# A change to a kernel

A Trainium2 kernel in raw Bass. Each change is traced through the code before it is run; then its result is given, and at the end why.

## The inputs

From the reference program:

~~~python
kernel_name = 'mk_conv_preact_d1_conv_nchw256_20b66c'
_drawn_inputs = setup_inputs
def setup_inputs(seed: int = 0):
    np.random.seed(seed)
    _w = jnp.asarray
    def _rec_inputs():
        import jax
        import jax.numpy as jnp
        _gk = jax.random.key(seed)
        x = -2.928e-05 + 0.1 * jax.random.normal(jax.random.fold_in(_gk, 1), (4, 256, 64, 64), jnp.float32)
        return x
    x = _rec_inputs()
    def _L0_conv_setup():
        import jax, jax.numpy as jnp
        import numpy as np
        B, C, H, W = (4, 256, 64, 64)
        CI = C // 2
        EPS = 1e-05
        key = jax.random.key(seed)
        ks = jax.random.split(key, 3)
        return {'x': jax.random.normal(ks[0], (B, C, H, W), dtype=jnp.float32) * 0.1, 'g_w': jax.random.normal(ks[1], (CI, C), dtype=jnp.float32) * 0.05, 'g_b': jnp.zeros((CI,), dtype=jnp.float32), 'W_w': jax.random.normal(ks[2], (C, CI), dtype=jnp.float32) * 0.05, 'W_b': jnp.zeros((C,), dtype=jnp.float32), 'gamma': jnp.ones((C,), dtype=jnp.float32), 'beta': jnp.zeros((C,), dtype=jnp.float32)}
    _L0_conv_all = _L0_conv_setup()
    _L0_conv_in = {k: v for k, v in _L0_conv_all.items() if k in ('g_w', 'g_b', 'W_w', 'W_b', 'gamma', 'beta', )}
    del _L0_conv_all
    return {
        "x": x,
        "L0_conv_g_w": _L0_conv_in["g_w"],
        "L0_conv_g_b": _L0_conv_in["g_b"],
        "L0_conv_W_w": _L0_conv_in["W_w"],
        "L0_conv_W_b": _L0_conv_in["W_b"],
        "L0_conv_gamma": _L0_conv_in["gamma"],
        "L0_conv_beta": _L0_conv_in["beta"],
    }
def setup_inputs(seed=0):
    import zlib
    import numpy as np
    out = dict(_drawn_inputs(seed))
    spreads = {'L0_conv_g_b': (0.0, 0.1),
     'L0_conv_W_b': (0.0, 0.1),
     'L0_conv_gamma': (1.0, 0.2),
     'L0_conv_beta': (0.0, 0.1)}
    factors = {}
    for name, (base, spread) in spreads.items():
        noise = np.random.default_rng([zlib.crc32(name.encode()), seed]).standard_normal(out[name].shape)
        drawn = base * np.exp(spread * noise) if base else spread * noise
        out[name] = jnp.asarray(drawn.astype(out[name].dtype))
    for name, factor in factors.items():
        out[name] = (out[name] * factor).astype(out[name].dtype)
    return out
~~~

## The kernel

This version passes the check below. Parts that the changes do not touch are left out, as marked.

~~~python
from contextlib import ExitStack
import concourse.bass as bass
from concourse import mybir
F32 = mybir.dt.float32
F32R = mybir.dt.float32r
ALU = mybir.AluOpType
ACT = mybir.ActivationFunctionType
AX = mybir.AxisListType
P = 128
B, C, N = 4, 256, 4096
CI = 128
K = C // P
W = 512
NB = N // W
T = W // P
TPB = NB * T
TILES = NB * TPB
X_CUTS = 2
GROUP = 8
GN_EPS, BN_EPS = 1e-5, 1e-5
SLOTS = 8
LBUFS = 5
HIS, LOS = 3, 2
LAG = 2
HEAD = 12
def pair(i, j):
    return i * NB - i * (i + 1) // 2 + (j - i - 1)
PAIRS = NB * (NB - 1) // 2
CHUNKS = [(j, c) for j in range(NB) for c in range(j, NB)]
CHUNK_NO = {jc: u for u, jc in enumerate(CHUNKS)}
SLOT = [0, 1, 2, 3, 4, 5, 6, 7,
        0, 1, 2, 3, 4, 5, 6,
        7, 0, 1, 2, 3, 4,
        5, 6, 7, 0, 1,
        2, 3, 4, 5,
        6, 7, 1,
        3, 2,
        3]
BEFORE = {u: max((v for v in range(u) if SLOT[v] == SLOT[u]), default=None) for u in range(len(CHUNKS))}
PRODUCTS = [(j, c, t) for j, c in CHUNKS for t in range(T)]
PRODUCT_NO = {jct: s for s, jct in enumerate(PRODUCTS)}
NPROD = len(PRODUCTS)
NLEFT = PAIRS * T
def plan_tiles(j):
    nr, nl = T * (NB - j), T * j
    end = 1 if j < NB - 1 else 0.12
    right = [(end * q / (nr - 1), j + q // T, q % T) for q in range(nr)]
    left = [(0.05 + 0.85 * (q + 0.5) / nl, q // T, q % T) for q in range(nl)]
    return [(c, r) for _, c, r in sorted(right + left)]
ORDER = [plan_tiles(j) for j in range(NB)]
def tile(p):
    j, i = divmod(p, TPB)
    c, r = ORDER[j][i]
    return j, c, r, c < j
LEFT = [p for p in range(TILES) if tile(p)[3]]
RIGHT = [p for p in range(TILES) if not tile(p)[3]]
LEFT_NO = {p: w for w, p in enumerate(LEFT)}
RIGHT_NO = {p: n for n, p in enumerate(RIGHT)}
LEFT_OF = {j: [w for w, p in enumerate(LEFT) if p // TPB == j] for j in range(1, NB)}
PE_SUMS = (NB - 2, NB - 1)
ADDED = [w for w, p in enumerate(LEFT) if p // TPB not in PE_SUMS]
NADD = len(ADDED)
HI_BUF = [p % HIS for p in range(TILES - 1)] + [1]
HI_BEFORE = [max(q for q in range(p - 2 * HIS, p) if HI_BUF[q % TILES] == HI_BUF[p]) for p in range(TILES)]
ADDS_AT = [[w for w in ADDED if min(LEFT[w] + 1, (LEFT[w] // TPB + 1) * TPB - 1) == p] for p in range(TILES)]
IN_PSUM = [p for p in range(TILES) if not tile(p)[3] or p // TPB in PE_SUMS]
PSUM_NO = {p: n for n, p in enumerate(IN_PSUM)}
def last_use(u):
    j, c = CHUNKS[u]
    return j * TPB + ORDER[j].index((c, T - 1))
def plan_products():
    at = {}
    for j in range(1, NB):
        n = T * (NB - j)
        steps = range((j - 1) * TPB, (j - 1) * TPB + 25)
        where = [s for s in steps if not tile(s)[3]]
        more = [s for s in steps if tile(s)[3]]
        lack = n - len(where)
        if lack > 0:
            where = sorted(where + [more[q * len(more) // lack] if more else steps[-1] for q in range(lack)])
        for q in range(n):
            c, t = j + q // T, q % T
            u = CHUNK_NO[j, c]
            step = where[q * len(where) // n]
            if BEFORE[u] is not None:
                step = max(step, last_use(BEFORE[u]) + 1 + (t // 2 if j == 1 else t))
            at[j, c, t] = min(step, j * TPB - 1)
    return at
PRODUCT_STEP = plan_products()
PRODUCTS_AT = [[x for x in PRODUCTS if PRODUCT_STEP.get(x) == s] for s in range(TILES)]
TAKE_STEP = {x: max(s, min(s + 1, x[0] * TPB - 3)) for x, s in PRODUCT_STEP.items()}
TAKES_AT = [[x for x in PRODUCTS if TAKE_STEP.get(x) == s] for s in range(TILES)]
COLS_STEP = {j: max(TAKE_STEP[x] for x in PRODUCTS if x[0] == j) for j in range(1, NB)}
ROWS_STEP = {j: min(COLS_STEP[j] + 1, j * TPB - 1) for j in range(1, NB)}
FIRST_EXP = -5
def plan_exps():
    at = {}
    for j, c in CHUNKS:
        merged = COLS_STEP[j] + 2 if j else 0
        for t in range(T):
            step = j * TPB + ORDER[j].index((c, 0)) - 7 + t
            at[j, c, t] = max(step, min(merged, j * TPB - LAG - 1)) if j else max(step, FIRST_EXP)
    return at
EXP_STEP = plan_exps()
assert all(s < j * TPB - LAG for j, s in COLS_STEP.items())
EXPS_AT = {s: [x for x in PRODUCTS if EXP_STEP[x] == s] for s in range(FIRST_EXP, TILES)}
EXP_NO = {x: n for n, x in enumerate(x for s in range(FIRST_EXP, TILES) for x in EXPS_AT[s])}
LAST_EXP = {j: max(EXP_NO[x] for x in EXP_NO if x[0] == j) for j in range(NB)}
SPILLS = {k: [u for u, (j, c) in enumerate(CHUNKS) if c > j and SLOT[u] == k] for k in range(SLOTS)}
LAST_IN_SLOT = {k: max(u for u in range(len(CHUNKS)) if SLOT[u] == k) for k in range(SLOTS)}
X_AT = (NB - 2) * TPB
STATS_AT = X_AT + 10
GROUP_AT = STATS_AT + NB
XN_AT = GROUP_AT + 4
NEXT_AT = XN_AT + 4
NEXT_PRODUCTS = {NEXT_AT + q: x for q, x in enumerate(PRODUCTS[:T * NB])}
assert max(NEXT_PRODUCTS) + 1 < TILES + FIRST_EXP
SPARE_FROM, SPARE_TO = last_use(LAST_IN_SLOT[0]) + 1, NEXT_AT
def plan_buffers():
    free = [0] * LBUFS + [SPARE_FROM] * T
    held = [None] * (LBUFS + T)
    buf, before, step = [], [], []
    for w, p in enumerate(LEFT):
        spare = p - 9 >= SPARE_FROM and p < SPARE_TO
        k = min(range(LBUFS + (T if spare else 0)), key=lambda k: (free[k], k))
        buf.append(k)
        before.append(held[k])
        step.append(max(p - 9, free[k]))
        held[k] = w
        free[k] = p + (-1 if w >= NADD else 2)
    return buf, before, step
LEFT_BUF, LEFT_BEFORE, LOAD_STEP = plan_buffers()
LOADS = {k: [w for w in range(NLEFT) if LEFT_BUF[w] == k] for k in range(LBUFS + T)}
SLOT_USE = [last_use(LAST_IN_SLOT[k]) for k in range(SLOTS)]
SLOT_USE[0] = max(LEFT[w] for w in range(NLEFT) if LEFT_BUF[w] >= LBUFS)
assert all(EXP_STEP[tile(LEFT[w])[1], tile(LEFT[w])[0], 0] < LEFT[LEFT_BEFORE[w]] - LAG
           for w in range(NLEFT) if LEFT_BEFORE[w] is not None)
SPILLS_AT = {}
for _u, (_j, _c) in enumerate(CHUNKS):
    if _c > _j:
        SPILLS_AT.setdefault(TAKE_STEP.get((_j, _c, T - 1), -1), []).append(_u)
INVERT_AT, TAKE_AT, SCALE_AT, WY_AT = 0, 1, 2, (5, 9)
G_AT = {T * (c - 1) - 1: c for c in range(2, NB)}
NEXT_G_AT = {TILES - 16 + 4 * c: c for c in range(2)}
assert all(s > p for s, c in NEXT_G_AT.items() for p in range(TILES) if tile(p)[1] <= c)
MAXROW_AT = {min(max(ROWS_STEP[j] + 2, LEFT[LEFT_OF[j - 1][-1]] - 1 if j > 1 else 0), LEFT[LEFT_OF[j][0]] - LAG - 1): j
             for j in range(1, NB)}
AHEAD = {s: min(w for w, p in enumerate(LEFT) if p > s + 6) for s in range(GROUP_AT + 2, max(NEXT_G_AT) + 1)}
FQ = 4
FW = N // FQ
PIECES = [(b, q) for b in range(B) for q in range(FQ)]
FIN_AT = {X_AT + 2 + 3 * q: (True, 2, q) for q in range(FQ)}
LAST_PRODUCT = max(max(PRODUCT_STEP.values()), SLOT_USE[0], SLOT_USE[1])
FIN_ORDER = [(True, q // FQ, q % FQ) for q in range(2 * FQ)] + [(False, q // FQ, q % FQ) for q in range(2 * FQ)]
FIN_AT |= {LAST_PRODUCT + 2 + 5 * n // 2: piece for n, piece in enumerate(FIN_ORDER)}
assert min(s for s, piece in FIN_AT.items() if piece[:2] == (False, 1)) > max(SLOT_USE[2], SLOT_USE[3]) + 1
assert max(FIN_AT) < TILES
def plan_shared(more):
    order = []
# ... lines 160 to 175 left out
SHARED = {more: plan_shared(more) for more in (False, True)}
LAST_HEAD_G = max(c for s, c in G_AT.items() if s < HEAD)
def nonlocal_block(nc, x, wg, bg, ww, vec, out):
    spill = nc.dram_tensor("spill", [PAIRS, P, T, W], F32, kind="Internal").ap()
    yd = nc.dram_tensor("yd", [B, CI, N], F32, kind="Internal").ap()
    xd = x.rearrange("b (k p) n -> b p k n", p=P)
    outd = out.rearrange("b (k p) n -> b p k n", p=P)
    with ExitStack() as ctx:
        def sb(name, shape, dt=F32):
            return ctx.enter_context(nc.sbuf_tensor(name, shape, dt))
        def psum(name, shape):
            return ctx.enter_context(nc.psum_tensor(name, shape, F32))
        def sem(name):
            return ctx.enter_context(nc.semaphore(name))
        with ExitStack() as scope:
            def scoped(name, shape):
                return scope.enter_context(nc.sbuf_tensor(name, shape, F32R))
# ... lines 193 to 200 left out
        ring = sb("ring", [P, SLOTS, T, W])
# ... lines 202 to 232 left out
        rsum = sb("rsum", [P, 2, T, NB])
        lsum = sb("lsum", [P, T])
# ... lines 235 to 239 left out
        bank = psum("bank", [P, 8, W])
# ... lines 241 to 252 left out
        gn_own = sem("gn_own")
        gn_in = sem("gn_in")
        gn_avg = sem("gn_avg")
# ... lines 256 to 273 left out
        loaded = [sem(f"loaded{k}") for k in range(LBUFS + T)]
        left_sub = sem("left_sub")
        left_exp = sem("left_exp")
        right_exp = sem("right_exp")
# ... lines 278 to 282 left out
        right_summed = sem("right_summed")
# ... lines 284 to 292 left out
        wy_counted = sem("wy_counted")
        bn_own = sem("bn_own")
        bn_var = sem("bn_var")
        bn_rstd = sem("bn_rstd")
        bn_ready = sem("bn_ready")
        fin_x = [sem(f"fin_x{b}") for b in range(B - 1)]
        fin_x_last = [sem(f"fin_x_last{q}") for q in range(FQ)]
        fin_y = [sem(f"fin_y{b}") for b in range(B)]
        fin_wy = sem("fin_wy")
        fin_scaled = sem("fin_scaled")
        fin_added = sem("fin_added")
        fin_out_first = [sem(f"fin_out_first{q}") for q in range(FQ)]
        fin_out = sem("fin_out")
        block = ctx.enter_context(nc.Block())
        def spill_count(n, u):
            mine = SPILLS[SLOT[u]]
            return n * (16 * len(mine)) + 16 * (mine.index(u) + 1)
        def left_at(w):
            k = LEFT_BUF[w]
            return lbuf[:, k, :] if k < LBUFS else ring[:, 0, k - LBUFS, :]
        def whole(p):
            return pps[:, PSUM_NO[p] % 2, :] if p in PSUM_NO else left_at(LEFT_NO[p])
        @block.sync
        def _(sp):
            def load_x(n, q):
                k, cut = divmod(q, X_CUTS)
                cols = slice(cut * (N // X_CUTS), (cut + 1) * (N // X_CUTS))
                sp.dma_start(xraw[:, k, cols], xd[bass.ds(n, 1), :, k, cols].rearrange("b p n -> p (b n)")
                             ).then_inc(x_in[q], 16)
            def send(n, u):
                sp.wait_ge(f_taken, n * NPROD + PRODUCT_NO[(*CHUNKS[u], T - 1)] + 1)
                sp.dma_start(spill[pair(*CHUNKS[u])], ring[:, SLOT[u], :, :]).then_inc(spilled[SLOT[u]], 16)
            def load_left(b, w):
                j, i, r, _ = tile(LEFT[w])
                v = LEFT_BEFORE[w]
                if v is None and LEFT_BUF[w] < LBUFS:
                    sp.wait_ge(spilled[SLOT[CHUNK_NO[i, j]]], spill_count(b, CHUNK_NO[i, j]))
                elif v is None:
                    sp.wait_ge(tile_used, b * TILES + SPARE_FROM)
                elif v < NADD:
                    sp.wait_ge(left_added, b * NADD + v + 1)
                else:
                    sp.wait_ge(left_exp, b * NLEFT + v + 1)
                sp.dma_start(left_at(w), spill[pair(i, j), :, r, :]).then_inc(loaded[LEFT_BUF[w]], 16)
            def store_y(b, j):
                sp.wait_ge(y_made, b * NB + j + 1)
                sp.dma_start(yd[bass.ds(b, 1), :, j * W:(j + 1) * W].rearrange("b p w -> p (b w)"), yn[:, :]
                             ).then_inc(y_stored, 16)
            def load_final(is_x, b, q):
                cols = slice(q * FW, (q + 1) * FW)
                if is_x:
                    sp.dma_start(fx[b][:, :, cols], xd[b, :, :, cols]
                                 ).then_inc(fin_x[b] if b < B - 1 else fin_x_last[q], 16)
                else:
                    sp.dma_start(fy[b][:, cols], yd[b, :, cols]).then_inc(fin_y[b], 16)
            def step(b, s, more, tail=False):
                if more and s == X_AT:
                    sp.wait_ge(tile_used, b * TILES + max(SLOT_USE[k] for k in range(SLOTS // 2, SLOTS)) + 1)
                    for q in range(K * X_CUTS):
                        load_x(b + 1, q)
# ... lines 353 to 365 left out
                if not more and s in FIN_AT:
                    is_x, n, q = FIN_AT[s]
                    if q == 0:
                        use = {(True, 2): SLOT_USE[4:8], (False, 0): SLOT_USE[0:2], (False, 1): SLOT_USE[2:4]}
                        if (is_x, n) in use:
                            sp.wait_ge(tile_used, b * TILES + max(use[is_x, n]) + 1)
                        if is_x and n == 0:
                            sp.wait_ge(f_made, B * NPROD)
                        if not is_x and n == 0:
                            sp.wait_ge(y_stored, (B - 1) * (16 * NB))
# ... lines 376 to 400 left out
            for f, (b, q) in enumerate(PIECES):
                cols = slice(q * FW, (q + 1) * FW)
                sp.wait_ge(fin_added, f + 1)
                sp.dma_start(outd[b, :, :, cols], fx[b][:, :, cols]
                             ).then_inc(fin_out if b > 0 else fin_out_first[q], 16)
                if b == 1:
                    sp.wait_ge(fin_out_first[q], 16)
# ... lines 408 to 410 left out
        def _(pool):
            def rstd(n):
                pool.wait_ge(gn_var, n + 1)
                nc.gpsimd.tensor_tensor(gst[:, 3, :], gst[:, 2, :], neghalf[:, :], ALU.pow).then_inc(gn_rstd, 1)
            def make_xl(n, c):
                cols = slice(c * W, (c + 1) * W)
                pool.wait_ge(xh_made, n * NB + c + 1)
                nc.gpsimd.tensor_tensor(xl[:, :, cols], xraw[:, :, cols], xh[:, :, cols].bitcast(F32),
                                        ALU.subtract).then_inc(xl_made, 1)
            def make_gl(b, c):
                pool.wait_ge(gh_made, b * NB + c + 1)
                nc.gpsimd.tensor_tensor(gl[:, c, :, :], lacc[:, :].rearrange("p (t c) -> p t c", t=T),
                                        gh[:, c, :, :].bitcast(F32), ALU.subtract).then_inc(gl_made, 1)
            def image(b, more):
                for c in range(len(NEXT_G_AT), NB):
                    make_gl(b, c)
                for w in range(NLEFT):
                    if more and w == AHEAD[GROUP_AT + 2]:
                        rstd(b + 1)
                    for c in range(NB):
                        if more and w == AHEAD[XN_AT + c]:
                            make_xl(b + 1, c)
                    for s, c in NEXT_G_AT.items():
                        if more and w == AHEAD[s]:
                            make_gl(b + 1, c)
                    j = tile(LEFT[w])[0]
                    if w == LEFT_OF[j][0]:
                        pool.wait_ge(maxrow_made, b * (NB - 1) + j)
                    mine = LOADS[LEFT_BUF[w]]
                    pool.wait_ge(loaded[LEFT_BUF[w]], b * (16 * len(mine)) + 16 * (mine.index(w) + 1))
                    nc.gpsimd.tensor_tensor(left_at(w), left_at(w), maxrow[:, :],
                                            ALU.subtract).then_inc(left_sub, 1)
            nc.gpsimd.memset(neghalf[:, :], -0.5)
            nc.gpsimd.memset(ones[:, :], 1.0)
            nc.gpsimd.memset(onesr[:, :].bitcast(F32), 1.0)
            nc.gpsimd.memset(ident[:, :], 0.0)
            nc.gpsimd.memset(gavg[:, :], 1.0 / GROUP).then_inc(zeroed, 1)
            pool.wait_ge(zeroed, 1)
            nc.gpsimd.affine_select(out=ident[:, :], in_=ident[:, :], compare_op=ALU.not_equal, fill=1.0, base=0,
                                    pattern=[[-1, P]], channel_multiplier=1)
            gv = gavg[:, :].rearrange("p (g c) -> p g c", c=GROUP)
            nc.gpsimd.affine_select(out=gv, in_=gv, compare_op=ALU.is_ge, fill=0.0, base=0,
                                    pattern=[[-GROUP, P // GROUP], [0, GROUP]], channel_multiplier=1).then_inc(zeroed, 1)
            pool.wait_ge(zeroed, 2)
            nc.gpsimd.affine_select(out=gv, in_=gv, compare_op=ALU.is_ge, fill=0.0, base=GROUP - 1,
                                    pattern=[[GROUP, P // GROUP], [0, GROUP]], channel_multiplier=-1
                                    ).then_inc(consts_made, 1)
            rstd(0)
            for c in range(NB):
                make_xl(0, c)
            for c in NEXT_G_AT.values():
                make_gl(0, c)
            with pool.Fori(0, B - 1) as b:
                image(b, True)
            image(B - 1, False)
            pool.wait_ge(bn_var, 1)
            nc.gpsimd.tensor_tensor(bnp[:, 0, :], bnp[:, 0, :], neghalf[:, :], ALU.pow).then_inc(bn_rstd, 1)
        @block.scalar
        def _(act):
            def make_xh(n, c):
                act.wait_ge(xn_made, n * NB + c + 1)
                nc.scalar.copy(xh[:, :, c * W:(c + 1) * W], xraw[:, :, c * W:(c + 1) * W]).then_inc(xh_made, 1)
            def make_gh(b, c, first=False):
                if c in NEXT_G_AT.values() and not first:
                    act.wait_ge(tile_used, (b - 1) * TILES + max(p for p in range(TILES) if tile(p)[1] == c) + 1)
                act.wait_ge(g_added, b * NB + c + 1)
                nc.scalar.copy(gh[:, c, :, :], lacc[:, :].rearrange("p (t c) -> p t c", t=T)).then_inc(gh_made, 1)
            def exp_right(b, j, c, t):
                u = CHUNK_NO[j, c]
                if t == 0:
                    act.wait_ge(max_made, b * NB + j + 1)
                    if c > j:
                        act.wait_ge(spilled[SLOT[u]], spill_count(b, u))
                nc.scalar.activation(ring[:, SLOT[u], t, :], ring[:, SLOT[u], t, :], ACT.Exp,
                                     bias=nmax[:, j % 2, t:t + 1], accum_out=rsum[:, j % 2, t, c:c + 1]
                                     ).then_inc(right_exp, 1)
            def take_maxrow(b, j):
                act.wait_ge(rows_made, b * (NB - 1) + j)
                if j > 1:
                    act.wait_ge(left_sub, b * NLEFT + LEFT_OF[j][0])
                nc.scalar.copy(maxrow[:, :], sps).then_inc(maxrow_made, 1)
            def exp_left(b, p):
                w = LEFT_NO[p]
                act.wait_ge(left_sub, b * NLEFT + w + 1)
                if p in PSUM_NO:
                    act.wait_ge(lo_made, b * TILES + IN_PSUM[PSUM_NO[p] - 2] + 1)
                nc.scalar.activation(whole(p), left_at(w), ACT.Exp).then_inc(left_exp, 1)
            def split_hi(b, p, first=False):
                if tile(p)[3]:
                    act.wait_ge(left_exp, b * NLEFT + LEFT_NO[p] + 1)
                else:
                    act.wait_ge(turned, b * (TILES - NLEFT) + RIGHT_NO[p] + 1)
                if HI_BEFORE[p] >= 0 or not first:
                    act.wait_ge(tile_used, b * TILES + HI_BEFORE[p] + 1)
                nc.scalar.copy(phi[:, HI_BUF[p], :], whole(p)).then_inc(hi_made, 1)
            def take_sums(b, j):
                act.wait_ge(tile_used, b * TILES + LEFT[LEFT_OF[j][-1]] + 1)
                nc.scalar.copy(lacc[0:1, :], lps[0:1, :]).then_inc(row_taken, 1)
            def take_inverse(b, j):
                act.wait_ge(inverse_spread, b * NB + j + 1)
                if j > 0:
                    act.wait_ge(wy_made, b * (K * NB) + K * j)
                    act.wait_ge(y_stored, b * (16 * NB) + 16 * j)
                nc.scalar.copy(yn[:, :], lps).then_inc(inverse_taken, 1)
            def step(b, s, more, tail=False, first=False):
                j, i = divmod(s, TPB)
                if tail and s == 0:
# ... lines 518 to 582 left out
        def _(dve):
            def count_x(n, i):
                k, c = divmod(2 * i, NB)
                if c % (NB // X_CUTS) == 0:
                    dve.wait_ge(x_in[k * X_CUTS + c // (NB // X_CUTS)], n * 16 + 16)
                for cc in (c, c + 1):
                    last = nc.vector.bn_stats(bst[:, k, cc, :], xraw[:, k, cc * W:(cc + 1) * W])
                last.then_inc(counted, 1)
            def group(n, stage):
# ... lines 592 to 597 left out
                elif stage == 1:
                    dve.wait_ge(gn_avg, n * 2 + 1)
                    nc.vector.tensor_copy(gst[:, 0, :], sps[:, 0:K]).then_inc(gn_own, 1)
                    dve.wait_ge(gn_own, n * 3 + 1)
                    nc.vector.tensor_tensor(gst[:, 1, :], mv[:, :, 0], gst[:, 0, :], ALU.subtract).then_inc(gn_own, 1)
                    dve.wait_ge(gn_own, n * 3 + 2)
                    nc.vector.tensor_tensor(gst[:, 1, :], gst[:, 1, :], gst[:, 1, :], ALU.mult).then_inc(gn_own, 1)
                    dve.wait_ge(gn_own, n * 3 + 3)
                    nc.vector.tensor_tensor(gst[:, 1, :], gst[:, 1, :], mv[:, :, 1], ALU.add).then_inc(gn_in, 1)
                elif stage == 2:
                    dve.wait_ge(gn_avg, n * 2 + 2)
                    nc.vector.tensor_scalar(gst[:, 2, :], sps[:, K:2 * K], GN_EPS, None, ALU.add).then_inc(gn_var, 1)
                else:
                    dve.wait_ge(gn_rstd, n + 1)
                    nc.vector.tensor_tensor(gnp[:, bass.ds(n, 1), 0, :].rearrange("p b k -> p (b k)"), gst[:, 0, :],
                                            gst[:, 3, :], ALU.mult)
                    nc.vector.tensor_scalar(gnp[:, bass.ds(n, 1), 1, :].rearrange("p b k -> p (b k)"), gst[:, 3, :],
                                            1.0, None, ALU.add).then_inc(gnp_made, 1)
            def make_xn(n, c):
                cols = slice(c * W, (c + 1) * W)
                for k in range(K):
                    last = nc.vector.tensor_scalar(xraw[:, k, cols], xraw[:, k, cols], gst[:, 0, k:k + 1],
                                                   gst[:, 3, k:k + 1], ALU.subtract, ALU.mult)
                last.then_inc(xn_made, 1)
            def add_bias(n, c, first=False):
                dve.wait_ge(g_made, n * NB + c + 1)
                if c == len(NEXT_G_AT) and not first:
                    dve.wait_ge(left_summed, n * (NB - 1))
                elif c > 0:
                    dve.wait_ge(gl_made, n * NB + c)
                elif not first:
                    dve.wait_ge(left_summed, n * (NB - 1) - 1)
                nc.vector.tensor_tensor(lacc[:, :].rearrange("p (t c) -> p t c", t=T),
                                        sps.rearrange("p (t c) -> p t c", t=T),
                                        bgb[:, :].unsqueeze(1).broadcast_to([P, T, CI]), ALU.add).then_inc(g_added, 1)
            def take_f(n, j, c, t, before=True):
                s = PRODUCT_NO[j, c, t]
                u = CHUNK_NO[j, c]
                if t == 0:
                    if BEFORE[u] is not None:
                        dve.wait_ge(tile_used, n * TILES + last_use(BEFORE[u]) + 1)
                    else:
                        if before:
                            dve.wait_ge(tile_used, n * TILES + SLOT_USE[u] + 1 - TILES)
                        if u >= SLOTS // 2:
                            dve.wait_ge(xl_made, n * NB + NB)
                dve.wait_ge(f_made, n * NPROD + s + 1)
                src = fps[:, s % 2, :]
                last = nc.vector.tensor_scalar(ring[:, SLOT[u], t, :], src, 1.0, None, ALU.mult, ALU.max,
                                               accum_out=rowm[:, t, c:c + 1])
                if c > j:
# ... lines 649 to 651 left out
                    else:
                        if t > 0:
                            dve.wait_ge(f_taken, n * NPROD + s)
                        last = nc.vector.tensor_tensor(cm, src, cm, ALU.max)
                last.then_inc(f_taken, 1)
            def merge_max(n, j):
                own_max = rmax[:, j % 2, :]
                steps = n * (2 * NB - 1)
                dve.wait_ge(f_taken, n * NPROD + PRODUCT_NO[j, NB - 1, T - 1] + 1)
                if j == 0:
                    nc.vector.tensor_reduce(own_max, rowm[:, :, j:], AX.X, ALU.max).then_inc(max_own, 1)
                    dve.wait_ge(max_own, steps + 1)
                else:
                    nc.vector.tensor_reduce(mx[:, 0, :], rowm[:, :, j:], AX.X, ALU.max)
                    dve.wait_ge(cols_made, n * (NB - 1) + j)
                    nc.vector.tensor_reduce(mx[:, 1, :], sps.rearrange("p (t c) -> p t c", t=T),
                                            AX.X, ALU.max).then_inc(max_own, 1)
                    dve.wait_ge(max_own, steps + 2 * j)
                    nc.vector.tensor_tensor(own_max, mx[:, 0, :], mx[:, 1, :], ALU.max).then_inc(max_own, 1)
                    dve.wait_ge(max_own, steps + 2 * j + 1)
                nc.vector.tensor_scalar(nmax[:, j % 2, :], own_max, -1.0, None, ALU.mult).then_inc(max_made, 1)
            def split_lo(b, p, first=False):
                dve.wait_ge(hi_made, b * TILES + p + 1)
                if p >= LOS or not first:
                    dve.wait_ge(tile_used, b * TILES + p - LOS + 1)
                nc.vector.tensor_tensor(plo[:, p % LOS, :], whole(p), phi[:, HI_BUF[p], :].bitcast(F32),
                                        ALU.subtract).then_inc(lo_made, 1)
            def add_left(b, w):
                if w == LEFT_OF[LEFT[w] // TPB][0]:
                    if w == 0:
                        dve.wait_ge(gl_made, b * NB + NB)
                    else:
                        dve.wait_ge(left_summed, b * (NB - 1) + LEFT[w] // TPB - 1)
                    nc.vector.tensor_copy(lacc[:, :], left_at(w)).then_inc(left_added, 1)
                else:
                    dve.wait_ge(left_added, b * NADD + w)
                    nc.vector.tensor_tensor(lacc[:, :], left_at(w), lacc[:, :], ALU.add).then_inc(left_added, 1)
            def sum_right(b, j):
                dve.wait_ge(right_exp, b * NPROD + LAST_EXP[j] + 1)
                nc.vector.tensor_reduce(lsum[:, :], rsum[:, j % 2, :, j:], AX.X, ALU.add).then_inc(right_summed, 1)
            def invert(b, j):
                dve.wait_ge(right_summed, b * NB + j + 1)
                if j > 0:
                    dve.wait_ge(left_summed, b * (NB - 1) + j)
                    nc.vector.tensor_tensor(lsum[:, :], lps[:, 0:2 * T].rearrange("p (t o) -> p t o", o=2)[:, :, 0],
                                            lsum[:, :], ALU.add).then_inc(summed, 1)
                    dve.wait_ge(summed, b * (NB - 1) + j)
                nc.vector.reciprocal(linv[:, :], lsum[:, :]).then_inc(inverted, 1)
            def scale(b, j):
                dve.wait_ge(inverse_taken, b * NB + j + 1)
                nc.vector.tensor_tensor(yn[:, :], yps[:, j % 2, :], yn[:, :], ALU.mult).then_inc(y_made, 1)
            def count_wy(b, j, h):
                dve.wait_ge(wy_made, b * (K * NB) + K * j + h + 1)
                nc.vector.bn_stats(bns[:, h, bass.ds(b * NB + j, 1), :].rearrange("p n s -> p (n s)"), sps
                                   ).then_inc(wy_counted, 1)
            def step(b, p, more, tail=False, first=False):
                j, i = divmod(p, TPB)
                split_lo(b, p, first)
                for w in ADDS_AT[p]:
# ... lines 711 to 773 left out
            dve.wait_ge(bn_own, 1)
            nc.vector.tensor_scalar(bnp[:, 0, :], bnmv[:, :, 1], BN_EPS, None, ALU.add).then_inc(bn_var, 1)
            dve.wait_ge(bn_rstd, 1)
            nc.vector.tensor_tensor(bnp[:, 1, :], bnp[:, 0, :], vecs[:, 1, :], ALU.mult)
            nc.vector.tensor_tensor(bnp[:, 2, :], bnmv[:, :, 0], vecs[:, 0, :], ALU.add).then_inc(bn_own, 1)
            dve.wait_ge(bn_own, 2)
            nc.vector.tensor_tensor(bnp[:, 2, :], bnp[:, 2, :], bnp[:, 1, :], ALU.mult)
# ... lines 781 to 783 left out
            dve.wait_ge(bn_own, 4)
            nc.vector.tensor_tensor(bnp[:, 3, :], bnp[:, 2, :], bnp[:, 3, :], ALU.add).then_inc(bn_own, 1)
            dve.wait_ge(bn_own, 5)
            for b in range(B):
# ... lines 788 to 799 left out
        def _(pe):
            last_image = B - 1
            def average(n, stage, first=False):
                if not first:
                    shared_free(n, "gn", 0, stage)
                pe.wait_ge(gn_in, n * 2 + stage + 1)
                nc.tensor.matmul(sps[:, K * stage:K * (stage + 1)], gavg[:, :], gst[:, 1, :] if stage else mv[:, :, 0],
                                 start=True, stop=True).then_inc(gn_avg, 1)
            def multiply(n, j, c, t, first=False):
                s = PRODUCT_NO[j, c, t]
                if j == 0 and t == 0:
                    pe.wait_ge(xl_made, n * NB + c + 1)
                if s >= 2 or not first:
                    pe.wait_ge(f_taken, n * NPROD + s - 1)
                rows = slice(j * W + t * P, j * W + (t + 1) * P)
                cols = slice(c * W, (c + 1) * W)
# ... lines 816 to 820 left out
                last.then_inc(f_made, 1)
            def make_g(b, c, first=False):
                if not first:
                    shared_free(b, "g", 0, c)
                elif c > 0:
                    pe.wait_ge(g_added, c)
                for r in range(T):
                    rows = slice(c * W + r * P, c * W + (r + 1) * P)
                    dst = sps[:, r * CI:(r + 1) * CI]
                    for k in range(K):
                        nc.tensor.matmul(dst, xh[:, k, rows], wgh[:, k, :], start=(k == 0), stop=False)
                        nc.tensor.matmul(dst, xh[:, k, rows], wgl[:, k, :], start=False, stop=False)
                        last = nc.tensor.matmul(dst, xl[:, k, rows], wgh[:, k, :], start=False, stop=(k == K - 1))
                last.then_inc(g_made, 1)
            def turn(b, p, first=False):
                j, c, r, left = tile(p)
                if left:
                    return
                pe.wait_ge(right_exp, b * NPROD + max(EXP_NO[j, c, t] for t in range(T)) + 1)
                n = PSUM_NO[p]
                if n >= 2:
                    pe.wait_ge(lo_made, b * TILES + IN_PSUM[n - 2] + 1)
                elif not first:
                    pe.wait_ge(lo_made, b * TILES + IN_PSUM[n - 2] + 1 - TILES)
                k = SLOT[CHUNK_NO[j, c]]
                for t in range(T):
                    last = nc.tensor.transpose(pps[:, n % 2, t * P:(t + 1) * P],
                                               ring[:, k, t, r * P:(r + 1) * P], ident[:, :])
                last.then_inc(turned, 1)
            def attend(b, p, first=False):
                j, c, r, left = tile(p)
                i = p % TPB
                y = yps[:, j % 2, :]
                if j == 0 and r == 0:
                    pe.wait_ge(gl_made, b * NB + c + 1)
                pe.wait_ge(lo_made, b * TILES + p + 1)
                if i == 0 and j != 1 and not first:
                    pe.wait_ge(y_made, b * NB + j - 1)
                hi, lo = phi[:, HI_BUF[p], :], plo[:, p % LOS, :]
                nc.tensor.matmul(y, gh[:, c, r, :], hi, start=(i == 0), stop=False)
                nc.tensor.matmul(y, gl[:, c, r, :], hi, start=False, stop=False)
                last = nc.tensor.matmul(y, gh[:, c, r, :], lo, start=False, stop=(i == TPB - 1))
                if left and j in PE_SUMS:
                    w = LEFT_NO[p]
                    begin = w == LEFT_OF[j][0]
                    if begin:
                        pe.wait_ge(inverse_taken, b * NB + j)
                    nc.tensor.matmul(lps, onesr[:, :], hi, start=begin, stop=False)
                    last = nc.tensor.matmul(lps, onesr[:, :], lo, start=False, stop=(w == LEFT_OF[j][-1]))
                last.then_inc(tile_used, 1)
            def shared_free(n, kind, j, h=0):
                order = SHARED[not isinstance(n, int)]
                at = next(q for q, use in enumerate(order) if use[1:] == (kind, j, h))
                image = n - order[at][0]
                ahead, kind, j, h = order[at - 1] if at else (0, "g", 0, LAST_HEAD_G)
                n = image + ahead
                if kind == "g":
                    pe.wait_ge(g_added, n * NB + h + 1)
                elif kind == "cols":
                    pe.wait_ge(max_made, n * NB + j + 1)
                elif kind == "rows":
                    pe.wait_ge(maxrow_made, n * (NB - 1) + j)
                elif kind == "gn" and h == 1:
                    pe.wait_ge(gn_var, n + 1)
                elif kind == "wy":
                    pe.wait_ge(wy_counted, n * (K * NB) + K * j + h + 1)
            def turn_cols(b, j):
                shared_free(b, "cols", j)
                pe.wait_ge(f_taken, b * NPROD + PRODUCT_NO[j - 1, j, T - 1] + 1)
                for t in range(T):
                    last = nc.tensor.transpose(sps[:, t * P:(t + 1) * P], colmax[:, j - 1, t * P:(t + 1) * P],
                                               ident[:, :])
                last.then_inc(cols_made, 1)
            def spread_rows(b, j):
                shared_free(b, "rows", j)
                for t in range(T):
                    last = nc.tensor.matmul(sps[:, t * P:(t + 1) * P], rmax[:, j % 2, t:t + 1].broadcast_to([P, P]),
                                            ident[:, :], start=True, stop=True)
                last.then_inc(rows_made, 1)
            def sum_left(b, j):
                if j in PE_SUMS:
                    pe.wait_ge(row_taken, b * len(PE_SUMS) + PE_SUMS.index(j) + 1)
                    src, one = lacc[0:1, :], ones[0:1, :]
                else:
                    pe.wait_ge(left_added, b * NADD + LEFT_OF[j][-1] + 1)
                    pe.wait_ge(inverse_taken, b * NB + j)
                    src, one = lacc[:, :], ones[:, :]
                for t in range(T):
                    last = nc.tensor.matmul(lps[:, 2 * t:2 * t + 2], src[:, t * P:(t + 1) * P], one,
                                            start=True, stop=True)
                last.then_inc(left_summed, 1)
            def spread_inverse(b, j):
                pe.wait_ge(inverted, b * NB + j + 1)
                for t in range(T):
                    last = nc.tensor.matmul(lps[:, t * P:(t + 1) * P], linv[:, t:t + 1].broadcast_to([P, P]),
                                            ident[:, :], start=True, stop=True)
                last.then_inc(inverse_spread, 1)
            def project(b, j, h):
                pe.wait_ge(y_made, b * NB + j + 1)
                shared_free(b, "wy", j, h)
                nc.tensor.matmul(sps, wwt[:, h * P:(h + 1) * P], yn[:, :], start=True, stop=True
                                 ).then_inc(wy_made, 1)
            def step(b, p, more, tail=False, first=False):
                j, i = divmod(p, TPB)
                if p + LAG < TILES:
# ... lines 926 to 953 left out
                if more and p - GROUP_AT in (0, 1):
                    average(b + 1, p - GROUP_AT)
            pe.wait_ge(consts_made, 1)
            for stage in range(2):
                average(0, stage, first=True)
            for x3 in PRODUCTS[:T * NB]:
                multiply(0, *x3, first=True)
            pe.wait_ge(wg_lo, 1)
            for c in NEXT_G_AT.values():
                make_g(0, c, first=True)
# ... lines 964 to 978 left out
            for f, (b, q) in enumerate(PIECES):
                if f == 0:
                    pe.wait_ge(wy_counted, B * K * NB)
                if f >= 2:
                    pe.wait_ge(fin_added, f - 1)
                if q == 0:
                    pe.wait_ge(fin_y[b], 16 * FQ)
                for k in range(K):
                    for h in range(FW // W):
# ... lines 988 to 990 left out
_INS = ("x", "wg", "bg", "ww", "vec")
def kernel(x, L0_conv_g_w, L0_conv_g_b, L0_conv_W_w, L0_conv_W_b, L0_conv_gamma, L0_conv_beta):
# ... lines 993 to 1005 left out
    args = [nc.dram_tensor(f"{n}_dram", given[n].shape, F32, kind="ExternalInput").ap() for n in _INS]
    out = nc.dram_tensor("out_dram", (B, C, N), F32, kind="ExternalOutput").ap()
# ... lines 1008 to 1011 left out
~~~

## The check

Each version is built for the chip and then run in the instruction-level simulator with its race detector on. The run must end, and the outputs must be finite and agree with the reference within bounds. A version can fail by a data race, a semaphore race, a deadlock, NaN or inf, wrong values, a read of memory that it has not written, or a refusal by the build. The simulator fills memory that was never written with NaN and refuses most reads of bytes that still belong to an earlier tile.

## Change 1, to the kernel above

~~~diff
--- before.py
+++ after.py
@@ -40,19 +40,29 @@
 PRODUCTS = [(j, c, t) for j, c in CHUNKS for t in range(T)]
 PRODUCT_NO = {jct: s for s, jct in enumerate(PRODUCTS)}
 NPROD = len(PRODUCTS)
-NLEFT = PAIRS * T
+def turned_self(j, c):
+    return c == j and 0 < j < NB - 1
 def plan_tiles(j):
-    nr, nl = T * (NB - j), T * j
-    end = 1 if j < NB - 1 else 0.12
-    right = [(end * q / (nr - 1), j + q // T, q % T) for q in range(nr)]
+    first = j + 1 if turned_self(j, j) else j
+    nr, nl = T * (NB - first), T * j
+    if j == NB - 1:
+        at = [0.04 * q for q in range(nr)]
+    elif j == NB - 2:
+        at = [0, 0.9, 0.95, 1]
+    else:
+        at = [q / (nr - 1) for q in range(nr)]
+    right = [(at[q], first + q // T, q % T) for q in range(nr)]
     left = [(0.05 + 0.85 * (q + 0.5) / nl, q // T, q % T) for q in range(nl)]
+    if first > j:
+        left += [(0.05 + 0.05 * q, j, q) for q in range(T)]
     return [(c, r) for _, c, r in sorted(right + left)]
 ORDER = [plan_tiles(j) for j in range(NB)]
 def tile(p):
     j, i = divmod(p, TPB)
     c, r = ORDER[j][i]
-    return j, c, r, c < j
+    return j, c, r, c < j or turned_self(j, c)
 LEFT = [p for p in range(TILES) if tile(p)[3]]
+NLEFT = len(LEFT)
 RIGHT = [p for p in range(TILES) if not tile(p)[3]]
 LEFT_NO = {p: w for w, p in enumerate(LEFT)}
 RIGHT_NO = {p: n for n, p in enumerate(RIGHT)}
@@ -78,13 +88,14 @@
         lack = n - len(where)
         if lack > 0:
             where = sorted(where + [more[q * len(more) // lack] if more else steps[-1] for q in range(lack)])
+        made = 0
         for q in range(n):
             c, t = j + q // T, q % T
             u = CHUNK_NO[j, c]
             step = where[q * len(where) // n]
             if BEFORE[u] is not None:
                 step = max(step, last_use(BEFORE[u]) + 1 + (t // 2 if j == 1 else t))
-            at[j, c, t] = min(step, j * TPB - 1)
+            at[j, c, t] = made = min(max(step, made), j * TPB - 1)
     return at
 PRODUCT_STEP = plan_products()
 PRODUCTS_AT = [[x for x in PRODUCTS if PRODUCT_STEP.get(x) == s] for s in range(TILES)]
@@ -96,6 +107,8 @@
 def plan_exps():
     at = {}
     for j, c in CHUNKS:
+        if turned_self(j, c):
+            continue
         merged = COLS_STEP[j] + 2 if j else 0
         for t in range(T):
             step = j * TPB + ORDER[j].index((c, 0)) - 7 + t
@@ -103,8 +116,9 @@
     return at
 EXP_STEP = plan_exps()
 assert all(s < j * TPB - LAG for j, s in COLS_STEP.items())
-EXPS_AT = {s: [x for x in PRODUCTS if EXP_STEP[x] == s] for s in range(FIRST_EXP, TILES)}
+EXPS_AT = {s: [x for x in PRODUCTS if EXP_STEP.get(x) == s] for s in range(FIRST_EXP, TILES)}
 EXP_NO = {x: n for n, x in enumerate(x for s in range(FIRST_EXP, TILES) for x in EXPS_AT[s])}
+NEXP = len(EXP_NO)
 LAST_EXP = {j: max(EXP_NO[x] for x in EXP_NO if x[0] == j) for j in range(NB)}
 SPILLS = {k: [u for u, (j, c) in enumerate(CHUNKS) if c > j and SLOT[u] == k] for k in range(SLOTS)}
 LAST_IN_SLOT = {k: max(u for u in range(len(CHUNKS)) if SLOT[u] == k) for k in range(SLOTS)}
@@ -121,6 +135,11 @@
     held = [None] * (LBUFS + T)
     buf, before, step = [], [], []
     for w, p in enumerate(LEFT):
+        if turned_self(*tile(p)[:2]):
+            buf.append(None)
+            before.append(None)
+            step.append(None)
+            continue
         spare = p - 9 >= SPARE_FROM and p < SPARE_TO
         k = min(range(LBUFS + (T if spare else 0)), key=lambda k: (free[k], k))
         buf.append(k)
@@ -132,7 +151,7 @@
 LEFT_BUF, LEFT_BEFORE, LOAD_STEP = plan_buffers()
 LOADS = {k: [w for w in range(NLEFT) if LEFT_BUF[w] == k] for k in range(LBUFS + T)}
 SLOT_USE = [last_use(LAST_IN_SLOT[k]) for k in range(SLOTS)]
-SLOT_USE[0] = max(LEFT[w] for w in range(NLEFT) if LEFT_BUF[w] >= LBUFS)
+SLOT_USE[0] = max(LEFT[w] for w in range(NLEFT) if LEFT_BUF[w] is not None and LEFT_BUF[w] >= LBUFS)
 assert all(EXP_STEP[tile(LEFT[w])[1], tile(LEFT[w])[0], 0] < LEFT[LEFT_BEFORE[w]] - LAG
            for w in range(NLEFT) if LEFT_BEFORE[w] is not None)
 SPILLS_AT = {}
@@ -308,6 +327,9 @@
             mine = SPILLS[SLOT[u]]
             return n * (16 * len(mine)) + 16 * (mine.index(u) + 1)
         def left_at(w):
+            j, c, row, _ = tile(LEFT[w])
+            if turned_self(j, c):
+                return ring[:, SLOT[CHUNK_NO[j, c]], row, :]
             k = LEFT_BUF[w]
             return lbuf[:, k, :] if k < LBUFS else ring[:, 0, k - LBUFS, :]
         def whole(p):
@@ -436,8 +458,9 @@
                     j = tile(LEFT[w])[0]
                     if w == LEFT_OF[j][0]:
                         pool.wait_ge(maxrow_made, b * (NB - 1) + j)
-                    mine = LOADS[LEFT_BUF[w]]
-                    pool.wait_ge(loaded[LEFT_BUF[w]], b * (16 * len(mine)) + 16 * (mine.index(w) + 1))
+                    if LEFT_BUF[w] is not None:
+                        mine = LOADS[LEFT_BUF[w]]
+                        pool.wait_ge(loaded[LEFT_BUF[w]], b * (16 * len(mine)) + 16 * (mine.index(w) + 1))
                     nc.gpsimd.tensor_tensor(left_at(w), left_at(w), maxrow[:, :],
                                             ALU.subtract).then_inc(left_sub, 1)
             nc.gpsimd.memset(neghalf[:, :], -0.5)
@@ -687,8 +710,9 @@
                     dve.wait_ge(left_added, b * NADD + w)
                     nc.vector.tensor_tensor(lacc[:, :], left_at(w), lacc[:, :], ALU.add).then_inc(left_added, 1)
             def sum_right(b, j):
-                dve.wait_ge(right_exp, b * NPROD + LAST_EXP[j] + 1)
-                nc.vector.tensor_reduce(lsum[:, :], rsum[:, j % 2, :, j:], AX.X, ALU.add).then_inc(right_summed, 1)
+                dve.wait_ge(right_exp, b * NEXP + LAST_EXP[j] + 1)
+                first = j + 1 if turned_self(j, j) else j
+                nc.vector.tensor_reduce(lsum[:, :], rsum[:, j % 2, :, first:], AX.X, ALU.add).then_inc(right_summed, 1)
             def invert(b, j):
                 dve.wait_ge(right_summed, b * NB + j + 1)
                 if j > 0:
@@ -836,7 +860,7 @@
                 j, c, r, left = tile(p)
                 if left:
                     return
-                pe.wait_ge(right_exp, b * NPROD + max(EXP_NO[j, c, t] for t in range(T)) + 1)
+                pe.wait_ge(right_exp, b * NEXP + max(EXP_NO[j, c, t] for t in range(T)) + 1)
                 n = PSUM_NO[p]
                 if n >= 2:
                     pe.wait_ge(lo_made, b * TILES + IN_PSUM[n - 2] + 1)
~~~

### Trace

1. Hunks in order.
 - `turned_self(j, c)` marks the diagonal chunk for j = 1..6. `plan_tiles` drops it from the rights and adds its four tiles at 0.05 to 0.20. `tile` calls them left, and `NLEFT` becomes `len(LEFT)`.
 - `plan_products` keeps steps monotone through `made`.
 - `plan_exps` skips these chunks; `EXPS_AT` uses `.get`; `NEXP` is new.
 - `plan_buffers` gives them `None`, and `SLOT_USE[0]` skips `None`.
 - `left_at` returns their `ring` slot. Pool skips the `loaded` wait for them.
 - `sum_right` and `turn` count `right_exp` by `NEXP`; the reduce starts at `j + 1`.

2. Tile lists. Row 1 has 24 rights, 4 lefts and 4 selfs, so 32 tiles. Row 6 has 4 rights, 24 lefts and 4 selfs, also 32. Row 7 has 4 and 28, with positions 0.04q, the same as before up to rounding. No (c, r) repeats, so every `ORDER[j].index` resolves. `NLEFT` is 112 + 24 = 136 and rights number 120, which matches `b * (TILES - NLEFT)` in the `turned` wait.

3. Is a self tile mathematically usable without a transpose? `ring[:, slot, r, :]` holds rows r*128+p of block (j, j) against its 512 columns. The product is x against itself, so the block is symmetric: partitions serve as keys and columns as queries. Pool subtracts the query maximum `maxrow`, `exp_left` has no bias, and `attend` uses `gh[:, c, r, :]` with c = j. The orientation is that of any left tile. The row maximum covers the diagonal through `rowm[:, :, j:]`, so exponents are at most about zero.

4. Denominator. For j ≤ 5 the self tiles are in `ADDED` and reach `lacc`; for j = 6 they enter the `lps` matmuls under `if left and j in PE_SUMS`. `sum_right` then starts at `first = j + 1`, so nothing is counted twice, and `rsum` column j, which row j no longer writes, is not read. At j = 6 the slice is column 7 alone, the width row 7 already used. `LAST_EXP[6]` exists through chunk (6, 7).

5. Semaphore `right_exp`. Each image now makes `NEXP` = 144 - 24 = 120 increments. Both printed waits use `b * NEXP`. `turned_self` chunks never reach `turn`'s `EXP_NO` lookup because `if left: return` precedes it. The Activation `step` is left out; the printed plan gives it only `EXPS_AT` entries.

6. Can Pool's in-place subtract on the ring race with `take_f`? Removing `loaded` leaves `maxrow_made`. At the row's first left, which is self tile 0 in rows 1..6, Pool waits `b * (NB - 1) + j`. That follows `rows_made`, the row maximum and `merge_max`, which waits for the row's last `f_taken`. Every `ring` write of the chunk therefore precedes. The diagonal is not spilled, so no DMA reads it.

7. Can the slot be refilled while a self tile is still read? Readers are Pool's in-place subtract, Activation's exp and, in rows 1..5, its hi copy, DVE's `split_lo`, and `add_left` one step later. The next `take_f` waits `tile_used` for the last self tile; `attend` follows `lo_made`, which follows `hi_made`. `tile_used` does not cover `add_left`, which is on DVE. Slot 0: (1,1) ends at step 41, its add is at 42, (2,3) products start at 42 and the take at 43. Slot 3: (6,6) ends at 200, (7,7) products start at 201. The printed ADDS order puts each add ahead of a later tile's `split_lo`; `attend` on PE waits for that `lo_made` before the product that refills the same row of the slot, and `take_f` waits for its `f_made`.

8. Slot 6 ends with (5,5), and next-image x is loaded near X_AT = 192. The SP wait takes the maximum of `SLOT_USE[4:8]`, which includes (5,6), whose last tile is after self 3. Its `lo_made` comes behind that tile's add on DVE. Closed.

9. Product steps. Row 2: slot 4 is freed by (1,5) at 54, so (2,7) runs 55..58, taken by 59. `COLS_STEP[2]` = 59 and rows at 60. Row 1: (1,7) waits for 27, is made at 28..29 and taken by 29, under the bound 30. Row 7: 201, 202, 203, 209. `made` keeps the f counters in `PRODUCT_NO` order.

10. Maxrow timing. First lefts are at 34, 65, 97, ..., 193, 226. `MAXROW_AT[1]` = min(32, 31) = 31, after rows at 30; `MAXROW_AT[2]` = 62, after 60. Row 6's first left stays at 193, as it was, so the PE wait on `inverse_taken` keeps its offset.

11. Exponentials. (6,7) now has index 0: candidates 185..188 against merged ≤ 187, before `turn` at 190. Its exp waits for `spilled`; the take is by step 185, and SP's earlier load waits concern tiles used no later than that. No cycle appears. In general t = 3 lands by j*32 - 3 while `turn` comes at j*32 - 2.

12. Build assertions. Does `max(FIN_AT) < TILES` still hold? It needs `LAST_PRODUCT` ≤ 216, since the last offset is 2 + 37. (3,6) ends at index 25, step 121, so `SPARE_FROM` = 122 and the first spare-eligible load is tile 133. Buffers then are free at 120, 122, 122 (four spares), 124, 126, 132, and cycle in nine with spares at positions 2..5. Row 4 supplies loads 0..14, row 5 15..34, row 6 35..58. In row 6 load q ≥ 4 is tile 197 + q. Tile 217 is load 55, position 1; tile 212 is load 50, position 5. So `SLOT_USE[0]` = 212, `LAST_PRODUCT` = 212, and the last final load is 251. The (False, 1) start is 244 > 230.

13. The `LEFT_BEFORE` assertion skips selfs, whose before is `None`. For (2,1), the chunk (1,2) exp is at 29 and any held tile gives at least 32. For (7,6), chunk (6,7) is at about 187, with held tiles in row 7 or late row 6. `EXP_STEP` keys always have i < j there.

14. PSUM. Selfs of rows 1..5 are not in `IN_PSUM`, so `whole` gives the ring. Row 6 selfs are, and `exp_left` waits for `lo_made` of the entry two earlier, which owns the same `pps` bank.

15. `None` in `LOAD_STEP`: the SP `step` lines that consume it are left out. An equality test would skip it; nothing printed compares it otherwise. `load_left` is not printed as reached for a self tile.

16. Nothing followed to a failure. The riskiest new access is Pool's subtract into the ring slot, closed by `pool.wait_ge(maxrow_made, b * (NB - 1) + j)`, and its later refill is closed by `last_use(BEFORE[u]) + 1`. The remaining doubt is in unprinted step code. A pass is forecast.

Verdict before the run: it passes the check (chance of passing: 86 in 100).

### Result

The version failed with a data race.

~~~text
PsumBankConflict: PSUM bank conflict (core 0): PE WRITE(bank) and the earlier DVE READ(bank) both use PSUM bank 7, partitions 0-31, and nothing orders them: the earlier instruction is DVE instruction #684 and engine PE is only synchronized with DVE instructions through #683.
Prior Instruction I-8280 : DVE TensorCopy wait:S[gn_avg]>=R[DVE_tmp_8277] out=[dt.float32@gst_set:[[8, 128], [1, 2]]] in=[dt.float32@bank_set+3584:[[4096, 128], [1, 2]]]  update:S[gn_own]++1
Current Instruction I-14196 :  PE Matmult out=[dt.float32@bank_set+3584:[[4096, 128], [1, 128]]] in=[dt.float32@ident_set:[[128, 128], [1, 128]], dt.float32@rmax_set+4:[[8, 128], [0, 128]]] start_tensor_calc=True stop_tensor_calc=True tile_size=(128, 128) tile_position=(0, 0) 
~~~

## Trying a fix

The message pairs DVE's `tensor_copy(gst[:, 0, :], sps[:, 0:K])`, after `gn_avg`, with PE's `spread_rows` on bank 7; `rmax_set+4` means an odd row. It is row 7. Change 1 ends (6,6) at step 200, and `where` becomes 192, 193, 201, 209. The last product is at 209, taken at 210, so `COLS_STEP[7]` is 210 and `ROWS_STEP[7]` 211. Before, they were 212 and 213. `GROUP_AT` is 210, so rows now falls between the averages, and `shared_free` has no wait behind stage 0. A wait there would not suffice: stage 1 would need `maxrow_made` at PE step 211, while `MAXROW_AT[7]` is 219, likely a deadlock. The repair tried here puts both uses behind stage 1, so the column step is floored at 212. Other rows' uses do not meet the averages.

~~~diff
--- before.py
+++ after.py
@@ -103,4 +103,5 @@
 TAKES_AT = [[x for x in PRODUCTS if TAKE_STEP.get(x) == s] for s in range(TILES)]
 COLS_STEP = {j: max(TAKE_STEP[x] for x in PRODUCTS if x[0] == j) for j in range(1, NB)}
+COLS_STEP[NB - 1] = max(COLS_STEP[NB - 1], (NB - 2) * TPB + 10 + NB + 2)
 ROWS_STEP = {j: min(COLS_STEP[j] + 1, j * TPB - 1) for j in range(1, NB)}
 FIRST_EXP = -5
~~~

Columns at 212 and rows at 213 restore the passing order: `turn_cols` follows stage 1 and waits for `gn_var`, which comes after both DVE reads. `MAXROW_AT[7]` stays 219, row 7's exponentials stay at 217 and later, and 212 keeps the assertion's bound of 222. No count changes. The remaining risk is a second fault later in the image, chiefly a left-out line that handles the `None` in `LOAD_STEP` or orders a ring slot. Chance of passing: 80 in 100.

The patched version passed the check.

The run confirms that moving row 7's columns and rows behind `average` stage 1 removes the race; the version was not run on a chip. The likely deadlock from a wait alone was not run and rests partly on left-out Activation steps. By the plan only `spread_rows` stood between the averages, with `turn_cols` ahead of both; that the columns had to move too was not shown, since a floor under `ROWS_STEP[7]` alone was not tried. The body of `plan_shared` is left out, so the order of uses in `SHARED` is read from the planned steps and the message. The patch cures the fault by schedule. It holds `turn_cols` and `spread_rows` of row 7 back two steps. `shared_free` still has no branch for "gn" with `h == 0`, a gap that a later shift could expose again.

## Why change 1 failed

Each use of `sps` must follow the reader of the use before it, and `shared_free` supplies that wait by kind. Stage 0 was safe without one because stage 1 came next and waited for `gn_in`, which follows the DVE copy.

A chip could be harmed. The Trainium skill's PSUM page says an overlapping TensorE write and VectorE read of one bank and quadrant raises an error and corrupts reads; a late read also gets the wrong mean.

The trace in hindsight. Step 9 is where the trace stopped short. It found row 7's products at "201, 202, 203, 209" but did not carry 209 on to the cols and rows steps. Step 10 looked at `MAXROW_AT`, first lefts and the rows steps of rows 1 and 2, not row 7's. Step 14, headed PSUM, examined only `pps`. No step visited `shared_free` or compared the new steps with `GROUP_AT` = 192 + 10 + 8 = 210.

The assumption left unchecked was that users of `sps` keep their old order. The printed code gave the means to doubt it: `if more and p - GROUP_AT in (0, 1)` places the averages, `elif kind == "gn" and h == 1` shows the missing case, and `spread_rows` has no wait of its own to make up for it.

Step 16's riskiest access, the Pool subtract, was not the place, and its remaining doubt about unprinted step code missed a gap in printed lines.

To carry over. When a change moves the planned steps of users of one shared PSUM bank, list the new order of uses and check that each predecessor's reader is waited for, in the hand-over function or by the next use itself. A missing case can be covered only by which use happened to come next.
